# A change to a kernel

A Trainium2 kernel in raw Bass. Each change is traced through the code before it is run; then its result is given, and at the end why.

## The inputs

The reference program's inputs, by name, type and shape:

~~~text
x: float32 [4, 96, 32, 32]
L0_conv_weight: float32 [96, 96, 96]
L0_conv_bias: float32 [96]
L0_conv_mask: float32 [96, 96, 96]
L1_conv_in_proj_w: float32 [384, 96]
L1_conv_conv_w: float32 [192, 1, 3, 3]
L1_conv_conv_b: float32 [192]
L1_conv_x_proj_w: float32 [4, 38, 192]
L1_conv_dt_proj_w: float32 [4, 192, 6]
L1_conv_dt_proj_b: float32 [4, 192]
L1_conv_A_log: float32 [4, 192, 16]
L1_conv_Ds: float32 [4, 192]
L1_conv_ln_g: float32 [192]
L1_conv_ln_b: float32 [192]
L1_conv_c1_w: float32 [384, 192, 1, 1]
L1_conv_c1_b: float32 [384]
L1_conv_bn1_g: float32 [384]
L1_conv_bn1_b: float32 [384]
L1_conv_bn1_m: float32 [384]
L1_conv_bn1_v: float32 [384]
L1_conv_c2_w: float32 [384, 1, 3, 3]
L1_conv_c2_b: float32 [384]
L1_conv_bn2_g: float32 [384]
L1_conv_bn2_b: float32 [384]
L1_conv_bn2_m: float32 [384]
L1_conv_bn2_v: float32 [384]
L1_conv_c3_w: float32 [96, 384, 1, 1]
L1_conv_c3_b: float32 [96]
L1_conv_se1_w: float32 [48, 96]
L1_conv_se1_b: float32 [48]
L1_conv_se2_w: float32 [96, 48]
L1_conv_se2_b: float32 [96]
L2_attn_Wqkv: float32 [96, 288]
L2_attn_bqkv: float32 [288]
L2_attn_Wff: float32 [96, 96]
L2_attn_bff: float32 [96]
L2_ffn_W1: float32 [384, 96]
L2_ffn_b1: float32 [384]
L2_ffn_W2: float32 [96, 384]
L2_ffn_b2: float32 [96]
L3_attn_Wqkv: float32 [96, 288]
L3_attn_bqkv: float32 [288]
L3_attn_Wff: float32 [96, 96]
L3_attn_bff: float32 [96]
L3_ffn_W1: float32 [384, 96]
L3_ffn_b1: float32 [384]
L3_ffn_W2: float32 [96, 384]
L3_ffn_b2: float32 [96]
~~~

## The kernel

This version passes the check below. Parts that the changes do not touch are left out, as marked.

~~~python
from contextlib import ExitStack
import numpy as np
import concourse.bass as bass
from concourse import mybir
ALU = mybir.AluOpType
ACT = mybir.ActivationFunctionType
F32 = mybir.dt.float32
I32 = mybir.dt.int32
BF16 = mybir.dt.bfloat16
F16 = mybir.dt.float16
F8 = mybir.dt.float8e5
AX = mybir.AxisListType.X
NB, C, HW = 4, 96, 32
L = HW * HW
HL = L // 2
PW = HW + 2
E, R, N, K = 192, 6, 16, 4
EB = E - 128
Q = 32
HID = 4 * C
NH, D = 6, C // 6
CH = 128
NCH = L // CH
NT = 2 * K
TURNS = 2 * NCH
ONE_ROW, DS_ROW = N + R, N + R + 2
GN_EPS, LN_EPS, BN_EPS, PHI_EPS = 1e-5, 1e-5, 1e-5, 1e-12
LOG_EXP = "natural_log_exp_and_others"
FLAT = 2.0 ** -26
OFF01 = [[(p // 4, Q + 4 * t + p % 4) for p in range(128)] for t in range(8)]
OFF2 = [[(p // 2, 2 * Q + 2 * t + p % 2) for p in range(128)] for t in range(16)]
DIAG = [[[(Q * j + p // 4, Q * j + (p // 4 + 4 * t + p % 4) % Q) for p in range(128)] for t in range(4)] for j in range(3)]
LAST = [(p, p // Q * Q + (p + Q // 2) % Q) for p in range(C)]
PAIRS = [(OFF01[t], 0) for t in range(8)] + [(OFF2[t], 3) for t in range(16)] \
    + [(DIAG[j][t], j) for j in range(3) for t in range(4)] + [(LAST, 4)]
NPAIR = len(PAIRS)
NRING = 5
NPC = 3
PIECE = [0, 13, 25, NPAIR]
def pair_index():
# ... lines 41 to 44 left out
    for t, (rows, _) in enumerate(PAIRS):
        for p, (a, b) in enumerate(rows):
            c[p, t], d[p, t] = a, b
            key = (min(a, b), max(a, b))
            if key not in seen:
                seen.add(key)
                use[p, t] = True
    assert len(seen) == C * (C + 1) // 2
    return c, d, use
COLS = {}
NCOL = 0
# ... lines 56 to 61 left out
WEIGHTS = [
# ... lines 63 to 71 left out
CONSTS = [
    ("k_grp", (C, C), F32),
    ("k_id", (128, 128), F32), ("k_tri", (128, 256), F32), ("k_ds", (K, 128), F32), ("k_mark", (128, 2), F32), ("k_head", (C, C), F32),
]
EVENTS = """setup_g setup_w setup_dma pair_dma0 pair_dma1 pair_dma2 pair_wt pair_wm wsym x_in out_dma setup xn_zero tc_zero tm_zero t_m pad_zero pad2_zero pad0_zero
# ... lines 77 to 82 left out
 c1_mm c1_act c2_dve c2_act c3_mm t3 se1 se1_r se2 se2_e l1_out
 xt xt_sb ln_st ln_ve ln_rs ln_nm ln_n ga ga_sb xn_tr xn_sb pv pv_sb vk vkm m1 m1s am ams att ao
 b_tr b_x8 up up16 up8 dn dn16 fo res_out fin
 dve_a act_a dve_b act_b dve_c act_c dve_d act_d""".split()
OWN = {"act_a": 1, "act_b": 1, "act_c": 4, "act_d": 1, "dve_a": 8, "dve_b": 21, "dve_c": 30, "dve_d": 32, "s_own": 11 * NT}
PREPARE = 24
ORDERS = {
# ... lines 90 to 116 left out
def order(engine):
    return ORDERS[engine]
SETUP = 16 * (len([n for n, _, _ in WEIGHTS if not n.startswith("pair")]) + len(CONSTS) - 1)
def hybrid_kernel(nc, x_dram, out_dram, pool_dram, y_dram, w, k):
    with ExitStack() as ctx:
        def sb(name, shape, dt=F32):
            return ctx.enter_context(nc.sbuf_tensor(name, shape, dt))
        ev = {n: ctx.enter_context(nc.semaphore(n)) for n in EVENTS}
        pa = ctx.enter_context(nc.psum_tensor("pa", [128, L], F32))
        pb = ctx.enter_context(nc.psum_tensor("pb", [128, L], F32))
        pc = ctx.enter_context(nc.psum_tensor("pc", [128, L], F32))
        px = ctx.enter_context(nc.psum_tensor("px", [128, L], F32))
        ps3 = [pa, pb, pa]
        W = {n: sb(n, [shape[0], shape[1]]) for n, shape, _ in WEIGHTS
             if not n.startswith(("pair", "w_1_", "w_2_", "r_", "w_ds"))}
        KC = {n: sb(n, [shape[0], shape[1]], dt) for n, shape, dt in CONSTS if n != "k_ds"}
# ... lines 133 to 135 left out
        w2q = {2: sb("w2q2", [128, 3 * C], F8), 3: sb("w2q3", [128, 3 * C], F8)}
        wsym = sb("wsym", [128, NPAIR * C])
        cols = W["cols"]
        derived = sb("derived", [128, 64])
# ... lines 140 to 150 left out
        def lay(engine, *streams):
            for c in order(engine):
                next(streams[int(c)], None)
            assert all(next(stream, None) is None for stream in streams), engine
        def run(part):
            for _ in part:
                pass
        def each(*parts, first=0):
            for s in range(first, NB):
                for part in parts:
                    yield from part(s)
        def row(buf, i, rows=128):
            return buf[0:rows, i * L:(i + 1) * L]
        def col(name, i=0, rows=128, base=0):
            o = COLS[name] + i
            return cols[base:base + rows, o:o + 1]
        def img(ap):
            return ap.rearrange("p (h w) -> p h w", w=HW)
        def rows(i, n=1, p=128):
            return arena[0:p, int(i * L):int((i + n) * L)]
        def full(i):
            return rows(i, 1, 128)
        def wh(ap):
            return ap.rearrange("p (h w) -> p w h", w=HW)
        def chunk(buf, c):
            return buf[:, c * CH:(c + 1) * CH]
        z = [rows(0), rows(1, 1, EB)]
        xi = [rows(2), rows(3, 1, EB)]
        xw = [rows(22), rows(21, 1, EB)]
        T_b, T_c = rows(4), (rows(5), rows(25))
        VT = rows(6, 6).rearrange("p (i d e) -> p i d e", i=TURNS, d=2)
        XB = rows(12, 4).rearrange("p (i e) -> p i e", i=TURNS)
        HS = rows(16, 1.5).rearrange("p (c e) -> p c e", c=NCH)
        GM = rows(17.5, 1).rearrange("p (i d l) -> p i d l", i=4, d=2)
        T_m = [[rows(18.5, 1)[:, (2 * t + i) * 2 * CH:(2 * t + i + 1) * 2 * CH] for i in range(2)] for t in range(2)]
        DLT = rows(18.5, 1.5).rearrange("p (i d e) -> p i d e", i=4, d=2)
        Y34, Y34n = (rows(i, 1.5).rearrange("p (c e) -> p c e", c=NCH) for i in (20, 21.5))
        YS = rows(23, 1.5).rearrange("p (c e) -> p c e", c=NCH)
        u = z
        t3 = rows(17.5, 1, C)
        s_x, s_u, s_t, s_D, s_Dp, s_V, s_S, s_a, s_q, s_g = (rows(6 + i) for i in range(10))
        s_h, s_o, s_sum = rows(18.5), rows(17.5), [rows(20), rows(21, 1, EB)]
        s_pick = rows(24.5, 0.5)[:, 0:128]
        yn = [rows(17.5), rows(18.5, 1, EB)]
        xn = rows(12, 1, C)
        dsum, mv, st = tiny[:, 24:40], stats[:, 80:96].rearrange("p (c t) -> p c t", t=2), stats[:, 32:80]
        staged = {"pair_m": rows(4, 4), "pair_wt": rows(8, 4), "pair_mt": rows(12, 4)}
        D_S1, D_B1, D_S2, D_B2, D_DSA, D_DSB, D_NSE2, D_B1Q, D_B2Q, D_EPS, D_SIG, D_AMAX = 0, 3, 6, 9, 12, 13, 14, 15, 21, 23, 24, 25
        D_ONE, D_LN1 = 31, 50
        D_TMP = 32
        def slot(n, rows=128):
            return ring[0:rows, (n % NRING) * L:(n % NRING + 1) * L]
        def pair_part(buf, i):
            return buf[:, PIECE[i] * C:PIECE[i + 1] * C]
        def dcol(i, rows=128):
            return derived[0:rows, i:i + 1]
        PH = HW // 2 + 2
        pads1 = [rows(13, 2)[:, 0:PW * PW].rearrange("p (h w) -> p h w", w=PW),
                 rows(13, 2)[:, PW * PW:PW * PW + PH * PW].rearrange("p (h w) -> p h w", w=PW)]
        pads2 = rows(6, 4)[:, 0:3 * PW * PW].rearrange("p (t h w) -> p t h w", t=3, w=PW)
        def tap(pad, t, n=HW):
            return pad[:, t // 3:t // 3 + n, t % 3:t % 3 + HW]
        def whole(T, h):
            return T[64:128, :].rearrange("p (w h) -> p h w", h=HW)[:, h * HW // 2:(h + 1) * HW // 2, :]
        conv_acc, conv_sig = [rows(15), rows(19.5, 0.5)], [rows(21), rows(24.5, 0.5)]
        c2_acc = [rows(10), rows(11), rows(17.5)]
        C1 = C + 1
        XT = sb("XT", [128, NCH * C])[:, :].rearrange("p (c e) -> p c e", c=NCH)
        XN = sb("XN", [128, NCH * 128])[:, :].rearrange("p (c e) -> p c e", c=NCH)
        wide = sb("wide", [128, 3 * HL + 3 * L // 4])
        XNT, image_out = wide[:, 0:L], wide[0:C, 0:L]
        W["w_ds"], KC["k_ds"] = wide[0:K, 0:E], wide[0:K, HL:HL + 128]
        h16 = [wide[:, m * HL:(m + 1) * HL].bitcast(F16) for m in range(3)]
        h8 = [wide[:, 3 * HL + m * (L // 4):3 * HL + (m + 1) * (L // 4)].bitcast(F8) for m in range(3)]
        y16 = sb("y16", [128, NCH * C // 2])[:, :].bitcast(F16).rearrange("p (c e) -> p c e", c=NCH)
        x8f = sb("x8", [128, L // 4])
        x8 = x8f[:, :].bitcast(F8)
        small = sb("small", [128, 4 * C1])
        ga_sb, pv_sb, vk_sb, a_sb = (small[0:n, i * C1:i * C1 + m] for i, (n, m) in enumerate(((C1, C1), (C1, C), (C, C), (C1, C))))
        a_full = small[:, 3 * C1:3 * C1 + C]
        m1_sb = {i: W[f"w_m{i}"] for i in (2, 3)}
        ln = sb("ln", [128, 96])
        ln_ve, ln_r, ln_t, ln_nb = (ln[:, 8 * i:8 * i + 8] for i in range(4))
        ln_s, ln_mv = ln[:, 32:80], ln[:, 80:96].rearrange("p (c t) -> p c t", t=2)
        p3 = pad0.rearrange("p (h w) -> p h w", w=PW)
        P23 = [pc[:, 0:HL], pc[:, HL:L]]
        P0 = [px[:, 0:HL], px[:, HL:L]]
        halves = [(h, slice(h * HL, (h + 1) * HL)) for h in range(2)]
        g_tiny = {"g0": tiny[0:C, 16:23], "g1": tiny[0:C, 0:7]}
        block = ctx.enter_context(nc.Block())
        @block.sync
        def _(sp):
            def load(s):
                sp.dma_start(x0[s % 2][:, :], x_dram[bass.ds(s, 1), :, :].rearrange("a c l -> (a c) l")).then_inc(ev["x_in"], 16)
            load(0)
            sp.dma_start(KC["k_grp"][:, :], k["k_grp"][:, :]).then_inc(ev["setup_g"], 16)
            def pool_rows(at, *steps):
                return bass.AP(tensor=pool_dram.tensor, offset=at * L, ap=[*steps, [1, L]])
            def spread(s):
                sp.wait_ge(ev["pooled"], s + 1)
                for j in range(3):
                    for again in range(2):
                        sp.dma_start(pool_dram[j, again * Q:(again + 1) * Q, :], pooled[j * Q:(j + 1) * Q, :]) \
                            .then_inc(ev["pool_out"], 16)
                sp.wait_ge(ev["pool_out"], (s + 1) * 6 * 16)
                if s:
                    sp.wait_ge(ev["l0_out"], s * 2)
                for j in range(3):
                    sp.dma_start(row(rep, j), pool_rows(2 * Q * j, [L, Q], [0, 4])).then_inc(ev["rep_in"], 16)
                for j in range(2):
                    half = row(rep, 3)[2 * Q * j:2 * Q * (j + 1), :]
                    sp.dma_start(half, pool_rows(2 * Q * j, [L, Q], [0, 2])).then_inc(ev["rep_in"], 16)
                for n in range(NPAIR):
                    m = s * NPAIR + n
                    if m >= NRING:
                        sp.wait_ge(ev["pair_mm"], m - NRING + 1)
                    if n < 8:
                        src = pool_rows(2 * Q + 4 * n, [0, Q], [L, 4])
                    elif n < 24:
                        src = pool_rows(4 * Q + 2 * (n - 8), [0, 2 * Q], [L, 2])
                    elif n < 36:
                        src = pool_rows(2 * Q * ((n - 24) // 4) + 4 * ((n - 24) % 4), [L, Q], [L, 4])
                    else:
                        src = pool_rows(Q // 2, [2 * Q * L, 3], [L, Q])
                    sp.dma_start(slot(m, len(PAIRS[n][0])), src).then_inc(ev[f"ring{m % NRING}"], 16)
            spread(0)
            sp.wait_ge(ev["setup"], 1)
            load(1)
            for s in range(1, NB):
                spread(s)
                if s + 1 < NB:
                    sp.wait_ge(ev["xt"], 2 * s)
                    load(s + 1)
            sp.wait_ge(ev["out_dma"], NB * 16)
        @block.tensor
        def _(pe):
            mm = nc.tensor.matmul
            def group_norm(g, s):
                if g == "g0" and s:
                    pe.wait_ge(ev["tb_wh"], s * 2)
                    pe.wait_ge(ev["tc_sb"], s * 2)
                pe.wait_ge(ev[g + "_sum"], s + 1)
                p, t = px, g_tiny[g]
                mm(p[0:C, 0:1], KC["k_grp"][:, :], t[:, 0:1], start=True, stop=True).then_inc(ev[g + "_mean"], 1)
                yield "in"
                pe.wait_ge(ev[g + "_sq"], s + 1)
                mm(p[0:C, 1:2], KC["k_grp"][:, :], t[:, 2:3], start=True, stop=True).then_inc(ev[g + "_var"], 1)
                yield "in"
            def layer0(s):
# ... lines 300 to 302 left out
                for t in range(NPAIR):
                    n = s * NPAIR + t
                    if s == 0 and t in PIECE:
                        pe.wait_ge(ev["wsym"], PIECE.index(t) + 1)
                    pe.wait_ge(ev["pair_pp"], n + 1)
                    for h, cs in halves:
                        k = len(PAIRS[t][0])
                        last = mm(px[0:C, cs], wsym[0:k, t * C:(t + 1) * C], slot(n)[0:k, cs],
                                  start=(t == 0), stop=(t == NPAIR - 1), skip_group_check=True)
                    last.then_inc(ev["pair_mm"], 1)
                    if n == PREPARE:
                        pe.wait_ge(ev["amax_in"], 1)
                        pe.transpose(pa[0:1, 0:128], derived[:, D_AMAX:D_AMAX + 1], KC["k_id"][:, :]).then_inc(ev["amax_tr"], 1)
                        mm(pb[:, 0:E], KC["k_ds"][:, :], W["w_ds"][:, :], start=True, stop=True).then_inc(ev["ds_row"], 1)
                    yield "layer0"
            def layer1_in(s):
# ... lines 319 to 321 left out
                def project(i, m):
                    if i:
                        pe.wait_ge(ev["in_copied"], s * 4 + i)
                    for h, cs in halves:
                        last = mm(px[0:m, cs], W["w_in"][:, i * 128:i * 128 + m], full(12)[:, cs], start=True, stop=True)
                    last.then_inc(ev["inproj"], 1)
                if s:
# ... lines 329 to 339 left out
                for h, cs in halves:
                    for t in range(2):
                        if h:
                            pe.wait_ge(ev[("tb_wh", "tc_sb")[t]], s * 2 + 1)
                        mm(P0[t], W["w_xp"][:, t * 128:(t + 1) * 128], xi[0][:, cs], start=True, stop=False)
                        mm(P0[t], W["w_xp"][:, 256 + t * 128:256 + (t + 1) * 128], full(3)[:, cs],
                           start=False, stop=True).then_inc(ev["proj"], 1)
                    yield "proj"
            def layer1_scan(s):
                for i in range(TURNS):
                    turn, n = i // NCH, s * TURNS + i
                    p, q = pa[:, i % 2 * HL:i % 2 * HL + 256], pb[:, i % 2 * HL:i % 2 * HL + 2 * E + 128]
                    if i >= 2:
                        pe.wait_ge(ev["d_xb"], n - 1)
# ... lines 354 to 362 left out
                    m = (128, EB)[turn]
                    pe.transpose(p[:, 0:128], chunk(xA, i % NCH), KC["k_id"][:, :])
                    pe.transpose(p[:, 128:128 + m], chunk(xB, i % NCH), KC["k_id"][0:m, 0:m]).then_inc(ev["d_tr"], 1)
                    yield "dt"
                    if i >= 2:
                        pe.wait_ge(ev["d_ex"], n - 1)
                    if turn == 0:
                        pe.transpose(q[:, 2 * E:2 * E + 128], chunk(T_b, i), KC["k_id"][:, :])
                    mm(q[:, 0:2 * E], chunk(T_b, i % NCH), W["w_dt"][:, turn * 2 * E:(turn + 1) * 2 * E], start=True, stop=True).then_inc(ev["d_mm"], 1)
                    yield "dt"
                pe.wait_ge(ev["d_ex"], s * TURNS + TURNS)
                mm(pb[0:1, 0:TURNS], KC["k_tri"][:, 127:128], dsum, start=True, stop=True).then_inc(ev["ds_sum"], 1)
                hp = pb[:, HL:HL + E]
                for k in range(NCH - 1):
                    for odd in range(2):
# ... lines 378 to 382 left out
                        for turn in range(2):
                            d, i = 2 * turn + odd, turn * NCH + c
                            last = mm(hp[Q * d:Q * d + Q, :], XB[:, i, E + Q * odd:E + Q * odd + Q], VT[:, i, odd, :],
                                      start=(k == 0), stop=True, skip_group_check=True)
                        last.then_inc(ev["h_mm"], 1)
                        yield "hs"
                def gram(q):
                    turn, c = 1 - q // NCH, q % NCH
                    pe.wait_ge(ev["t_m"], 2 * (s * TURNS + q + 1))
                    if q >= 2:
                        pe.wait_ge(ev["w_gm"], s * TURNS + q - 1)
                    o = q % 2 * HL
                    mm(pa[:, o:o + 2 * CH], chunk(T_b, c), T_m[turn][q % 2], start=True, stop=True).then_inc(ev["w_g"], 1)
                gram(0)
                if s == 0:
# ... lines 398 to 400 left out
                for q in range(TURNS):
# ... lines 402 to 406 left out
                    if q >= 2:
                        done = q - 1
                        pe.wait_ge(ev["w_o"], s * NCH + min(done, NCH))
                        if done > NCH:
                            pe.wait_ge(ev["n_o"], s * NCH + done - NCH)
                    g, o = GM[:, q % 4, :, :], q % 2 * HL
                    y = pb[:, o:o + E]
                    mm(y, g[:, 0, :], VT[:, turn * NCH + c, 0, :], start=True, stop=False)
                    mm(y, chunk(T_c[turn], c), HS[:, c, :], start=False, stop=False)
                    mm(y, g[:, 1, :], VT[:, turn * NCH + c, 1, :], start=False, stop=True).then_inc(ev["w_y"], 1)
                    yield "wh" if turn else "nat"
                    if q == NCH - 1:
                        yield "turn"
            def full_scan(s):
                for j in range(NT):
                    d, e, m = j // 2, (0, 128)[j % 2], (128, EB)[j % 2]
                    g = slice(64 * (d // 2), 64 * (d // 2) + 64)
                    for h, cs in halves:
                        last = mm(pa[0:m, cs], W["w_dt"][g, d // 2 * 2 * E + d % 2 * E + e:d // 2 * 2 * E + d % 2 * E + e + m], T_b[g, cs], start=True, stop=True)
                    last.then_inc(ev["s_mm"], 1)
                    pe.wait_ge(ev["s_dv"], s * NT + j + 1)
                    with pe.Fori(0, N) as n:
                        at = s * NT * N + j * N + n
                        pe.wait_ge(ev["s_sel"], at + 1)
                        for p, t in ((pa, T_b), (pb, T_c[d // 2])):
                            for h, cs in halves:
                                last = mm(p[:, cs], s_pick, t[:, cs], start=True, stop=True)
                        last.then_inc(ev["s_bc"], 1)
                    pe.wait_ge(ev["s_acc"], s * NT + j + 1)
                pe.wait_ge(ev["s_ys"], s + 1)
                for c in range(NCH):
                    if c >= 2:
                        pe.wait_ge(ev["s_out"], s * NCH + c - 1)
                    o = c % 2 * HL
                    pe.transpose(pa[:, o:o + 128], chunk(s_sum[0], c), KC["k_id"][:, :])
                    pe.transpose(pa[:, o + 128:o + E], chunk(s_sum[1], c), KC["k_id"][0:EB, 0:EB]).then_inc(ev["s_tr"], 1)
            def layer1_out(s):
                yield "ln"
                for c in range(NCH):
                    pe.wait_ge(ev["lm_n"], s * NCH + c + 1)
                    pe.transpose(chunk(pa, c), YS[:, c, 0:128], KC["k_id"][:, :])
                    last = pe.transpose(chunk(pb[0:EB, :], c), YS[:, c, 128:E], KC["k_id"][:, :])
                    if c % 4 == 3:
                        last.then_inc(ev["lm_tr"], 1)
                    if c % 2:
                        yield "ln"
                for m in range(3):
                    if m == 2:
                        pe.wait_ge(ev["c1_act"], s * 3 + 1)
                    for h, cs in halves:
                        if m == 0:
                            pe.wait_ge(ev["lm_u"], s * 2 + h + 1)
                        mm(ps3[m][:, cs], W["w_c1"][:, m * 128:(m + 1) * 128], u[0][:, cs], start=True, stop=False)
                        last = mm(ps3[m][:, cs], W["w_c1"][:, 384 + m * 128:384 + (m + 1) * 128], full(1)[:, cs],
                                  start=False, stop=True)
                    last.then_inc(ev["c1_mm"], 1)
                    yield "c1"
            def layer1_end(s):
                if s:
                    pe.wait_ge(ev["fin"], 2 * s)
                for m in range(3):
                    pe.wait_ge(ev["c2_act"], s * 3 + m + 1)
                    for h in range(2):
                        last = mm(P23[h][0:C, :], W["w_c3"][:, m * C:(m + 1) * C], c2_acc[m][:, h * HL:(h + 1) * HL],
                                  start=(m == 0), stop=(m == 2), skip_group_check=True)
                    if m < 2:
                        yield "c3"
                last.then_inc(ev["c3_mm"], 1)
                yield "se"
                pe.wait_ge(ev["t3"], s + 1)
                mm(pc[0:48, 0:1], W["w_se1"][:, :], tiny[0:C, 9:10], start=True, stop=True).then_inc(ev["se1"], 1)
                yield "se"
                pe.wait_ge(ev["se1_r"], s + 1)
                mm(pc[0:C, HL:HL + 1], W["w_se2"][:, :], tiny[0:48, 10:11], start=True, stop=True).then_inc(ev["se2"], 1)
                yield "se"
            def attention(i, s):
                k, wait = 2 * s + i - 2, pe.wait_ge
                yield "l23"
                for c in range(NCH):
                    wait(ev["ln_n"], 16 * k + c + 1)
                    mm(P23[0][0:C1, 0:C1], XN[:, c, 0:C1], XN[:, c, 0:C1], start=(c == 0), stop=(c == NCH - 1))\
                        .then_inc(ev["ga"], 1)
                    if c % 2:
                        yield "l23"
                for c in range(4, NCH):
                    last = pe.transpose(chunk(P23[1], c - 4), XN[:, c, :], KC["k_id"][:, :])
                last.then_inc(ev["xn_tr"], 1)
                yield "l23"
                wait(ev["ga_sb"], k + 1)
                for c in range(4):
                    last = pe.transpose(chunk(P23[0], c), XN[:, c, :], KC["k_id"][:, :])
                last.then_inc(ev["xn_tr"], 1)
                wait(ev["xn_sb"], 2 * k + 1)
                mm(P23[1][0:C1, 0:C], ga_sb, W[f"w_v{i}"][:, :], start=True, stop=True).then_inc(ev["pv"], 1)
                yield "l23"
                wait(ev["pv_sb"], k + 1)
                mm(P23[1][0:C, 128:128 + C], pv_sb, W[f"w_k{i}"][:, :], start=True, stop=True).then_inc(ev["vk"], 1)
                yield "l23"
                wait(ev["vkm"], k + 1)
                mm(P23[1][0:C, 256:256 + C], vk_sb, W[f"w_ff{i}"][:, :], start=True, stop=True).then_inc(ev["m1"], 1)
                yield "l23"
                wait(ev["m1s"], k + 1)
                mm(P23[1][0:C1, 384:384 + C], W[f"w_q{i}"][:, :], m1_sb[i][:, :], start=True, stop=True).then_inc(ev["am"], 1)
                yield "l23"
                wait(ev["ams"], k + 1)
                wait(ev["xn_sb"], 2 * k + 2)
                for c in range(NCH):
                    last = mm(P23[c // 4][:, c % 4 * C:c % 4 * C + C], chunk(XNT, c), a_full, start=True, stop=True)
                    if c % 4 == 3:
                        last.then_inc(ev["att"], 1)
                        yield "l23"
            def feed_forward(i, s):
                k, wait = 2 * s + i - 2, pe.wait_ge
                yield "l23"
                for c in range(NCH):
                    wait(ev["ln_n"], 16 * k + 8 + c + 1)
                    last = pe.transpose(chunk(P23[c // 4][0:C, :], c % 4), XN[:, c, 0:C], KC["k_id"][:, :])
                    if c % 4 == 3:
                        last.then_inc(ev["b_tr"], 1)
                    if c % 2:
                        yield "l23"
                wait(ev["b_x8"], 2 * k + 2)
                for m in range(3):
                    for h, cs in halves:
                        if m:
                            yield "l23"
                            wait(ev["up16"], 6 * k + 2 * m + h - 1)
                        mm(P23[h], w1q[i][:, m * 128:(m + 1) * 128], x8[:, cs], start=True, stop=True).then_inc(ev["up"], 1)
                    yield "l23"
                wait(ev["up8"], 3 * k + 3)
                for c in range(NCH):
                    for m in range(3):
                        last = mm(P23[c // 4][:, c % 4 * C:c % 4 * C + C], chunk(h8[m], c), w2q[i][:, m * C:(m + 1) * C],
                                  start=(m == 0), stop=(m == 2))
                    if c % 4 == 3:
                        last.then_inc(ev["dn"], 1)
                        yield "l23"
            def layers23(s):
                pe.wait_ge(ev["l1_out"], s + 1)
                if s:
                    pe.wait_ge(ev["fin"], 2 * s)
                for c in range(NCH):
                    last = pe.transpose(P23[c // 4][:, c % 4 * C:c % 4 * C + C], chunk(x0[s % 2], c), KC["k_id"][0:C, 0:C])
                    if c % 4 == 3:
                        last.then_inc(ev["xt"], 1)
                yield "l23"
                for i in (2, 3):
                    yield from attention(i, s)
                    yield from feed_forward(i, s)
                for c in range(NCH):
                    if c % 4 == 0:
                        pe.wait_ge(ev["fo"], 4 * s + 2 + c // 4 + 1)
                    last = pe.transpose(chunk(P23[c // 4][0:C, :], c % 4), XT[:, c, :], KC["k_id"][:, :])
                    if c % 4 == 3:
                        last.then_inc(ev["res_out"], 1)
                yield "l23"
            def layer1_choose(s):
                pe.wait_ge(ev["flag"], s + 1)
                flat = pe.value_load(flag_i[0:1, 0:1], min_val=0, max_val=1)
                with pe.If(flat):
                    pe.sem_inc(ev["s_mm"], NT)
                    pe.sem_inc(ev["s_bc"], NT * N)
                    pe.sem_inc(ev["s_tr"], NCH)
                with pe.Else():
                    full_scan(s)
                yield "choose"
            pe.wait_ge(ev["setup_g"], 16)
            run(layer0(0))
            pe.wait_ge(ev["setup_w"], SETUP)
            pe.wait_ge(ev["setup"], 1)
            lay("pe", each(layer1_in, layer1_scan, layer1_choose), each(layer1_out, layer1_end), each(layers23), each(layer0, first=1))
        @block.scalar
        def _(act):
            fn = nc.scalar.activation
            own_a = Chain(act, ev["act_a"], OWN["act_a"])
            own = Chain(act, ev["act_b"], OWN["act_b"])
            own_d = Chain(act, ev["act_d"], OWN["act_d"])
            own_c = Chain(act, ev["act_c"], OWN["act_c"])
            def group_norm(g, s, x, junk, own):
                t = g_tiny[g]
                yield "in"
                act.wait_ge(ev[g + "_nm"], s + 1)
                fn(junk, x, ACT.Square, bias=t[:, 1:2], accum_out=t[:, 2:3]).then_inc(ev[g + "_sq"], 1)
                yield "in"
                act.wait_ge(ev[g + "_ve"], s + 1)
                own(fn(t[:, 4:5], t[:, 3:4], ACT.Ln), s)
                fn(t[:, 4:5], t[:, 4:5], ACT.Exp, scale=-0.5).then_inc(ev[g + "_rs"], 1)
                yield "in"
            def token_norm(j, s):
                yield "l23"
                act.wait_ge(ev["ln_ve"], j + 1)
                own_c(fn(ln_r, ln_ve, ACT.Ln), s)
                fn(ln_r, ln_r, ACT.Exp, scale=-0.5).then_inc(ev["ln_rs"], 1)
                yield "l23"
                act.wait_ge(ev["ln_nm"], j + 1)
                for c in range(NCH):
                    fn(XN[:, c, 0:C], XT[:, c, :], ACT.Identity, scale=ln_r[:, c:c + 1], bias=ln_nb[:, c:c + 1]).then_inc(ev["ln_n"], 1)
                    if c % 2:
                        yield "l23"
            def layer0(s):
                own_a.start()
                yield from group_norm("g0", s, x0[s % 2][:, :], pooled[:, :], own_a)
                for _ in range(5 + 2 + NPAIR + 1):
                    yield "layer0"
                own_a.end()
            def layer1_in(s):
# ... lines 613 to 617 left out
                act.wait_ge(ev["inproj"], s * 4 + 1)
                fn(pads1[0][:, 1:1 + HW, 1:1 + HW], img(px[:, :]), ACT.Copy).then_inc(ev["in_copied"], 1)
                yield "in"
                act.wait_ge(ev["inproj"], s * 4 + 2)
                n = (PH - 1) * HW
                fn(pads1[1][0:64, 1:PH, 1:1 + HW], img(px[0:64, 0:n]), ACT.Copy)
                fn(pads1[1][64:128, 0:PH - 1, 1:1 + HW], img(px[64:128, L - n:L]), ACT.Copy).then_inc(ev["in_copied"], 1)
                yield "in"
                act.wait_ge(ev["conv"], s * 2 + 1)
# ... lines 627 to 631 left out
                for i in range(2):
                    if s:
                        act.wait_ge(ev["c1_mm"], s * 3)
                    act.wait_ge(ev["inproj"], s * 4 + 3 + i)
                    fn(z[i], px[0:(128, EB)[i], :], ACT.Copy).then_inc(ev["in_copied"], 1)
                    yield "in"
                for h, cs in halves:
                    act.wait_ge(ev["proj"], s * 4 + 2 * h + 1)
                    fn(T_b[0:64, cs], P0[0][0:64, :], ACT.Identity, bias=KC["k_mark"][0:64, 0:1]).then_inc(ev["tb_nat"], 1)
                    fn(whole(T_b, h), img(P0[0][64:128, :]), ACT.Identity, bias=KC["k_mark"][64:128, 0:1]).then_inc(ev["tb_wh"], 1)
                    yield "proj"
            def layer1_scan(s):
                for i in range(TURNS):
                    n = s * TURNS + i
                    act.wait_ge(ev["d_tr"], n + 1)
                    fn(XB[:, i, 0:E], pa[:, i % 2 * HL:i % 2 * HL + E], ACT.Copy).then_inc(ev["d_xb"], 1)
                    yield "dt"
                    act.wait_ge(ev["d_mm"], n + 1)
                    if i < NCH:
                        both = pb[:, i % 2 * HL + 2 * E:i % 2 * HL + 2 * E + 128]
                        fn(XB[:, i:TURNS:NCH, E:256], both.rearrange("p (t n) -> p t n", t=2), ACT.Copy)
                    if i >= 4:
                        act.wait_ge(ev["d_v"], n - 3)
                    fn(DLT[:, i % 4, :, :], pb[:, i % 2 * HL:i % 2 * HL + 2 * E].rearrange("p (d e) -> p d e", d=2), ACT.Exp,
                       accum_out=dsum[:, i:i + 1]).then_inc(ev["d_ex"], 1)
                    yield "dt"
                hp = pb[:, HL:HL + E]
                for k in range(NCH - 1):
                    for odd in range(2):
# ... lines 661 to 666 left out
                def store(c):
                    act.wait_ge(ev["w_o"], s * NCH + c + 1)
                    to = y_dram.rearrange("(h w) e -> w h e", w=HW)
                    act.dma_start(to[4 * c:4 * c + 4, :, :], Y34[:, c, :]).then_inc(ev["y_out"], 16)
                for c in range(NCH):
                    act.wait_ge(ev["w_y"], s * TURNS + c + 1)
                    fn(Y34[:, c, :], pb[:, c % 2 * HL:c % 2 * HL + E], ACT.Copy).then_inc(ev["w_o"], 1)
                    if c:
                        store(c - 1)
# ... lines 676 to 679 left out
                for h in range(2):
                    part = y_dram[h * HL:(h + 1) * HL, :].rearrange("(c p) e -> p c e", p=CH)
                    act.dma_start(Y34n[:, 4 * h:4 * h + 4, :], part).then_inc(ev["y_in"], 16)
                yield "nat"
            def full_scan(s):
# ... lines 685 to 702 left out
                for c in range(NCH):
                    act.wait_ge(ev["s_tr"], s * NCH + c + 1)
                    fn(YS[:, c, :], pa[:, c % 2 * HL:c % 2 * HL + E], ACT.Copy).then_inc(ev["s_out"], 1)
                nc.scalar.preload_act_table_set(LOG_EXP)
            def layer1_out(s):
# ... lines 708 to 729 left out
            def layer1_end(s):
                yield "se"
                act.wait_ge(ev["c3_mm"], s + 1)
                fn(t3, pc[0:C, :], ACT.Identity, bias=col("c3_b", 0, C), accum_out=tiny[0:C, 9:10]).then_inc(ev["t3"], 1)
                yield "se"
                act.wait_ge(ev["se1"], s + 1)
                fn(tiny[0:48, 10:11], pc[0:48, 0:1], ACT.Relu, scale=1.0 / L, bias=col("se1_b", 0, 48)).then_inc(ev["se1_r"], 1)
                yield "se"
                act.wait_ge(ev["se2"], s + 1)
                fn(tiny[0:C, 11:12], pc[0:C, HL:HL + 1], ACT.Exp, scale=-1.0, bias=dcol(D_NSE2, C)).then_inc(ev["se2_e"], 1)
                yield "se"
            def attention(i, s):
                k, wait = 2 * s + i - 2, act.wait_ge
                yield from token_norm(2 * k, s)
                yield "l23"
                wait(ev["ga"], NCH * k + NCH)
                fn(ga_sb, P23[0][0:C1, 0:C1], ACT.Copy).then_inc(ev["ga_sb"], 1)
                yield "l23"
                wait(ev["pv"], k + 1)
                fn(pv_sb, P23[1][0:C1, 0:C], ACT.Copy).then_inc(ev["pv_sb"], 1)
                yield "l23"
                wait(ev["m1"], k + 1)
                fn(m1_sb[i][0:C, :], P23[1][0:C, 256:256 + C], ACT.Copy).then_inc(ev["m1s"], 1)
                yield "l23"
                wait(ev["am"], k + 1)
                fn(a_sb, P23[1][0:C1, 384:384 + C], ACT.Copy).then_inc(ev["ams"], 1)
                yield "l23"
            def feed_forward(i, s):
                k = 2 * s + i - 2
                yield from token_norm(2 * k + 1, s)
                yield "l23"
                for m in range(3):
                    for h, cs in halves:
                        act.wait_ge(ev["up"], 6 * k + 2 * m + h + 1)
                        fn(h16[m][:, cs], P23[h], ACT.Copy).then_inc(ev["up16"], 1)
                        yield "l23"
                for h in range(2):
                    act.wait_ge(ev["dn"], 2 * k + h + 1)
                    fn(y16[:, 4 * h:4 * h + 4, :], P23[h][:, 0:4 * C].rearrange("p (c e) -> p c e", c=4), ACT.Copy).then_inc(ev["dn16"], 1)
                yield "l23"
# ... lines 770 to 788 left out
            def bring_pairs(i):
                for dst, name in ((wsym, "pair_w"), *((b, n) for n, b in staged.items())):
                    act.dma_start(pair_part(dst, i), pair_part(w[name], i)).then_inc(ev[f"pair_dma{i}"], 16)
            def bring_rest():
                for n in W:
                    act.dma_start(W[n][:, :], w[n][:, :]).then_inc(ev["setup_w"], 16)
                for n, _, _ in CONSTS:
                    if n != "k_grp":
                        act.dma_start(KC[n][:, :], k[n][:, :]).then_inc(ev["setup_w"], 16)
                for i in (2, 3):
                    act.dma_start(b2r[i][:, :], w[f"r_b2_{i}"].broadcast_to([128, C])).then_inc(ev["setup_w"], 16)
                    act.dma_start(x0[1][:, (i - 2) * HID:(i - 1) * HID], w[f"w_1_{i}"][:, :]).then_inc(ev["setup_w"], 16)
                    act.dma_start(z[0][:, (i - 2) * 3 * C:(i - 1) * 3 * C], w[f"w_2_{i}"][:, :]).then_inc(ev["setup_w"], 16)
# ... lines 802 to 830 left out
        def _(dve):
# ... lines 832 to 838 left out
            def newton(own, s, out, first, square, value, part):
                own(v.tensor_tensor(square, square, value, mul), s)
                yield part
                own(v.tensor_scalar(square, square, -0.5, 1.5, mul, add), s)
                yield part
                own(v.tensor_tensor(out, first, square, mul), s)
                yield part
            def group_norm(g, s, x, out, scale, own):
                p, t = px, g_tiny[g]
                v.reduce_sum(t[:, 0:1], x, AX).then_inc(ev[g + "_sum"], 1)
                yield "in"
# ... lines 850 to 864 left out
            def token_norm(j, s):
                for c in range(NCH):
                    last = v.bn_stats(out=ln_s[:, 6 * c:6 * c + 6], in_=XT[:, c, :])
                    if c == 3:
                        yield "l23"
                last.then_inc(ev["ln_st"], 1)
                yield "l23"
                dve.wait_ge(ev["ln_st"], j + 1)
                for c in range(NCH):
                    last = v.bn_aggr(out=ln_mv[:, c, :], in_=ln_s[:, 6 * c:6 * c + 6])
                own_c(last, s)
                v.tensor_scalar(ln_ve, ln_mv[:, :, 1], LN_EPS, None, add).then_inc(ev["ln_ve"], 1)
                yield "l23"
                dve.wait_ge(ev["ln_rs"], j + 1)
                own_c(v.tensor_tensor(ln_t, ln_r, ln_r, mul), s)
                own_c(v.tensor_tensor(ln_t, ln_t, ln_ve, mul), s)
                own_c(v.tensor_scalar(ln_t, ln_t, -0.5, 1.5, mul, add), s)
                own_c(v.tensor_tensor(ln_r, ln_r, ln_t, mul), s)
                v.scalar_tensor_tensor(ln_nb, ln_mv[:, :, 0], -1.0, ln_r, mul, mul).then_inc(ev["ln_nm"], 1)
                yield "l23"
            def layer0(s):
# ... lines 886 to 913 left out
                for h, cs in halves:
                    v.scalar_tensor_tensor(x0[s % 2][:, cs], px[0:C, cs], col("bias0", 0, C), x0[s % 2][:, cs], add, add) \
                        .then_inc(ev["l0_out"], 1)
                yield "layer0"
                own_a.end()
            def depthwise(own, s, acc, pad, n, i, name, done, part):
                for t in range(9):
                    src, w = tap(pad, t, n), col(name, 9 * i + t)
                    if t == 0:
                        ins = v.tensor_scalar(img(acc), src, w, None, mul)
                    else:
                        ins = v.scalar_tensor_tensor(img(acc), src, w, img(acc), mul, add)
                    if t < 8:
                        own(ins, s)
                    else:
                        ins.then_inc(ev[done], 1)
                    yield part
            def layer1_in(s):
# ... lines 932 to 948 left out
                for h, cs in halves:
                    dve.wait_ge(ev["proj"], s * 4 + 2 * h + 2)
                    v.tensor_scalar(T_c[0][0:64, cs], P0[1][0:64, :], KC["k_mark"][0:64, 1:2], None, add)
                    v.tensor_scalar(whole(T_c[1], h), img(P0[1][64:128, :]), KC["k_mark"][64:128, 1:2], None, add).then_inc(ev["tc_sb"], 1)
                    yield "proj"
                    if h == 0:
                        yield "proj"
            def layer1_scan(s):
                yield "dt"
                def masked(q):
                    dve.wait_ge(ev["w_g"], s * TURNS + q + 1)
                    if q >= 4:
                        dve.wait_ge(ev["w_y"], s * TURNS + q - 3)
                    o = q % 2 * HL
                    v.tensor_tensor(GM[:, q % 4, :, :], pa[:, o:o + 2 * CH].rearrange("p (d l) -> p d l", d=2),
                                    KC["k_tri"][:, :].rearrange("p (d l) -> p d l", d=2), mul).then_inc(ev["w_gm"], 1)
                dve.wait_ge(ev["ds_sum"], s + 1)
                v.reduce_sum(flag_f[0:1, 0:1], pb[0:1, 0:TURNS], AX).then_inc(ev["ds_red"], 1)
# ... lines 967 to 971 left out
                def natural(c):
                    dve.wait_ge(ev["w_y"], s * TURNS + NCH + c + 1)
                    if c % 4 == 0:
                        dve.wait_ge(ev["y_in"], s * 32 + 32)
                    o = c % 2 * HL
                    v.tensor_tensor(YS[:, c, :], pb[:, o:o + E], Y34n[:, c, :], add).then_inc(ev["n_o"], 1)
                for q in range(1, TURNS):
# ... lines 979 to 989 left out
            def full_scan(s):
                one.start()
                for j in range(NT):
# ... lines 993 to 1017 left out
                    with dve.Fori(0, N) as k:
                        at = s * NT * N + j * N + k
                        v.tensor_copy(s_pick, KC["k_id"][:, bass.ds(k + Q * d, 1)].broadcast_to([128, 128]))
                        v.tensor_scalar(tiny[:, 12:13], cols[:, bass.ds(k + (COLS["A_log"] + j * N), 1)], -1.0, None, mul) \
                            .then_inc(ev["s_sel"], 1)
# ... lines 1023 to 1083 left out
            def layer1_end(s):
                yield "se"
                dve.wait_ge(ev["se2_e"], s + 1)
                own_d(v.tensor_scalar(tiny[0:C, 11:12], tiny[0:C, 11:12], 1.0, None, add), s)
                own_d(v.reciprocal(tiny[0:C, 11:12], tiny[0:C, 11:12]), s)
                own_d(v.tensor_scalar(tiny[0:C, 11:12], tiny[0:C, 11:12], 1.0, None, add), s)
                v.scalar_tensor_tensor(x0[s % 2][:, :], t3, tiny[0:C, 11:12], x0[s % 2][:, :], mul, add).then_inc(ev["l1_out"], 1)
                own_d.end()
                yield "se"
            def attention(i, s):
                k, wait = 2 * s + i - 2, dve.wait_ge
                if i == 2:
                    wait(ev["xt_sb"], 2 * s + 2)
                else:
                    wait(ev["fo"], 2 * k)
                yield from token_norm(2 * k, s)
                yield "l23"
                if s and i == 2:
                    wait(ev["out_dma"], s * 16)
                wait(ev["xn_tr"], 2 * k + 1)
                v.tensor_copy(XNT[:, HL:L], P23[1]).then_inc(ev["xn_sb"], 1)
                yield "l23"
                wait(ev["xn_tr"], 2 * k + 2)
                v.tensor_copy(XNT[:, 0:HL], P23[0]).then_inc(ev["xn_sb"], 1)
                yield "l23"
                wait(ev["vk"], k + 1)
                v.tensor_tensor(vk_sb, P23[1][0:C, 128:128 + C], KC["k_head"][:, :], mul).then_inc(ev["vkm"], 1)
                yield "l23"
                for h in range(2):
                    wait(ev["att"], 2 * k + h + 1)
                    part = XT[:, 4 * h:4 * h + 4, :]
                    v.tensor_tensor(part, P23[h][:, 0:4 * C].rearrange("p (c e) -> p c e", c=4), part, add).then_inc(ev["ao"], 1)
                    yield "l23"
            def feed_forward(i, s):
                k, wait = 2 * s + i - 2, dve.wait_ge
                wait(ev["ao"], 2 * k + 2)
                yield from token_norm(2 * k + 1, s)
                yield "l23"
                for h, cs in halves:
                    wait(ev["b_tr"], 2 * k + h + 1)
                    v.tensor_copy(x8[0:C, cs], P23[h][0:C, :], saturate=False).then_inc(ev["b_x8"], 1)
                    yield "l23"
                for m in range(3):
                    wait(ev["up16"], 6 * k + 2 * m + 2)
                    own_c(v.tensor_scalar(h16[m], h16[m], dcol(D_B1Q + 3 * (i - 2) + m), 0.0, add, ALU.max), s)
                    v.tensor_copy(h8[m], h16[m], saturate=False).then_inc(ev["up8"], 1)
                    yield "l23"
                bias = b2r[i][:, :].rearrange("p (c e) -> p c e", c=1).broadcast_to([128, 4, C])
                for h in range(2):
                    wait(ev["dn16"], 2 * k + h + 1)
                    y, part = y16[:, 4 * h:4 * h + 4, :], XT[:, 4 * h:4 * h + 4, :]
                    own_c(v.tensor_tensor(y, y, bias, add), s)
                    v.tensor_tensor(part, part, y, add).then_inc(ev["fo"], 1)
                    yield "l23"
# ... lines 1138 to 1153 left out
                    def three(n):
                        return cols[:, COLS[n]:COLS[n] + 3]
# ... lines 1156 to 1187 left out
            def symmetric(i):
                dve.wait_ge(ev[f"pair_dma{i}"], 64)
                v.tensor_tensor(pair_part(wsym, i), pair_part(wsym, i), pair_part(staged["pair_m"], i), mul).then_inc(ev["pair_wm"], 1)
                dve.wait_ge(ev["pair_wm"], i + 1)
                dve.wait_ge(ev["pair_wt"], i + 1)
                v.tensor_tensor(pair_part(wsym, i), pair_part(wsym, i), pair_part(staged["pair_wt"], i), add).then_inc(ev["wsym"], 1)
            def layer1_choose(s):
                dve.wait_ge(ev["flag"], s + 1)
# ... lines 1196 to 1206 left out
            def layers23(s):
                own_c.start()
                yield "l23"
                for i in (2, 3):
                    yield from attention(i, s)
                    yield from feed_forward(i, s)
                yield "l23"
                own_c.end()
# ... lines 1215 to 1217 left out
        def _(pool):
            g = nc.gpsimd
            def wh_copy(s):
                for i in range(2):
                    pool.wait_ge(ev["xi_done"], s * 3 + 1 + 2 * i)
                    if i == 0:
                        pool.wait_ge(ev["inproj"], s * 4 + 4)
                    g.tensor_copy(xw[i].rearrange("p (w h) -> p w h", h=HW), wh(xi[i])).then_inc(ev["x_wh"], 1)
            def edge():
                g.memset(p3[:, 0:PW:PW - 1, :], 0.0).then_inc(ev["pad0_zero"], 1)
                g.memset(p3[:, 1:1 + HW, 0:PW:PW - 1], 0.0).then_inc(ev["pad0_zero"], 1)
# ... lines 1229 to 1233 left out
            pool.wait_ge(ev["setup"], 1)
            pool.wait_ge(ev["wsym"], NPC)
            g.memset(T_c[0][64:128, :], 0.0).then_inc(ev["tc_zero"], 1)
            g.memset(T_c[1][0:64, :], 0.0).then_inc(ev["tc_zero"], 1)
            pool.wait_ge(ev["tc_zero"], 2)
            g.memset(rows(13, 2), 0.0).then_inc(ev["pad_zero"], 1)
            wh_copy(0)
            for s in range(NB):
                if s + 1 < NB:
                    pool.wait_ge(ev["pair_pp"], (s + 1) * NPAIR)
                    edge()
# ... lines 1245 to 1268 left out
                pool.wait_ge(ev["lm_st"], s + 1)
                if s + 1 < NB:
                    g.memset(full(12)[C:128, :], 0.0).then_inc(ev["xn_zero"], 1)
                    pool.wait_ge(ev["xn_zero"], s + 1)
                    g.memset(rows(13, 2), 0.0).then_inc(ev["pad_zero"], 1)
                g.memset(rows(6, 4)[:, 0:3 * PW * PW], 0.0).then_inc(ev["pad2_zero"], 1)
                if s + 1 < NB:
                    wh_copy(s + 1)
class Chain:
    def __init__(self, engine, sem, per):
        self.engine, self.sem, self.per, self.k, self.base = engine, sem, per, 0, 0
    def k0(self, ins):
        ins.then_inc(self.sem, 1)
        self.base += 1
        self.engine.wait_ge(self.sem, self.base)
    def start(self):
        self.k = 0
    def __call__(self, ins, s):
        ins.then_inc(self.sem, 1)
        self.k += 1
        self.engine.wait_ge(self.sem, s * self.per + self.base + self.k)
    def end(self):
        assert self.k == self.per, (self.k, self.per)
def build(nc):
    x = nc.dram_tensor("x_dram", (NB, C, L), F32, kind="ExternalInput").ap()
    w = {n: nc.dram_tensor(n + "_dram", shape, dt, kind="ExternalInput").ap() for n, shape, dt in WEIGHTS}
    k = {n: nc.dram_tensor(n + "_dram", shape, dt, kind="ExternalInput").ap() for n, shape, dt in CONSTS}
    out = nc.dram_tensor("out_dram", (NB, C, L), F32, kind="ExternalOutput").ap()
    y = nc.dram_tensor("y_dram", (L, E), F32, kind="Internal").ap()
    pooled = nc.dram_tensor("pool_dram", (3, 2 * Q, L), F32, kind="Internal").ap()
    hybrid_kernel(nc, x, out, pooled, y, w, k)
def constants():
    f = np.float32
    grp = np.arange(C) // 3
    return {
        "k_grp": np.where(grp[:, None] == grp[None, :], -1.0 / (3 * L), 0.0).astype(f),
        "k_id": np.eye(128, dtype=f),
        "k_tri": np.concatenate([np.triu(np.ones((128, 128), f)), np.tril(np.ones((128, 128), f))], axis=1),
        "k_ds": np.tile((np.arange(128) == DS_ROW).astype(f), (K, 1)),
        "k_mark": np.stack([np.arange(128) % Q == ONE_ROW, np.arange(128) == DS_ROW], axis=1).astype(f),
        "k_head": np.where(np.arange(C)[:, None] // D == np.arange(C)[None, :] // D, D ** -0.5, 0.0).astype(f),
    }
# ... lines 1311 to 1314 left out
    def put(name, a, at=0, base=0):
        a = np.asarray(a, f).reshape(a.shape[0], -1)
        o = COLS[name] + at
        cols[base:base + a.shape[0], o:o + a.shape[1]] = a
    def put_ab(name, a, n=1):
        put(name, a[:128])
        for b in (0, 64):
            put(name, a[128:], n, b)
    def put_m(name, a, n=1):
        for m in range(3):
            put(name, a[128 * m:128 * (m + 1)], n * m)
# ... lines 1326 to 1384 left out
def kernel(**inputs):
    import concourse.bacc as bacc
    from concourse.bass_utils import run_bass_kernel_spmd
    inputs = {n: np.asarray(a) for n, a in inputs.items()}
    nc = bacc.Bacc("TRN2", target_bir_lowering=False, num_devices=1)
    build(nc)
    arrays = {"x": inputs["x"].reshape(NB, C, L), **layout(inputs), **constants()}
    arrays = {n + "_dram": np.ascontiguousarray(a) for n, a in arrays.items()}
    r = run_bass_kernel_spmd(nc, [arrays], core_ids=[0])
    return r.results[0]["out_dram"].reshape(NB, C, HW, HW)
~~~

## The check

Each version is built for the chip and then run in the instruction-level simulator with its race detector on. The run must end, and the outputs must be finite and agree with the reference within bounds. A version can fail by a data race, a semaphore race, a deadlock, NaN or inf, wrong values, a read of memory that it has not written, or a refusal by the build. The simulator fills memory that was never written with NaN and refuses most reads of bytes that still belong to an earlier tile. The race detector takes semaphore waits and drains, with what follows from them, as order. Queue order serves between TensorE's matmuls and transposes, except in the row-tile case below; on another engine it does not order a compute instruction's write after an earlier compute instruction's read, whatever the distance. It also counts as data races, when nothing orders them, two engines on one PSUM bank and 32-partition quadrant, reads included; two matmuls from different row tiles of one tiling mode into one bank and quadrant; and two Pool instructions in which different Q7 cores both read or both write the same 16 partitions, the cores being counted from each operand's start partition. A wait on an engine's compute instruction covers its earlier compute instructions. Most reads of SBUF or PSUM bytes last written under another tensor's name are refused, padding included.

## Change 1, to the kernel above

~~~diff
--- before.py
+++ after.py
@@ -235,6 +235,7 @@
         p3 = pad0.rearrange("p (h w) -> p h w", w=PW)
         P23 = [pc[:, 0:HL], pc[:, HL:L]]
         P0 = [px[:, 0:HL], px[:, HL:L]]
+        filler, fill_id = KC["k_tri"][:, :].bitcast(BF16), KC["k_id"][:, :].bitcast(BF16)
         halves = [(h, slice(h * HL, (h + 1) * HL)) for h in range(2)]
         g_tiny = {"g0": tiny[0:C, 16:23], "g1": tiny[0:C, 0:7]}
         block = ctx.enter_context(nc.Block())
@@ -479,9 +480,20 @@
                 pe.wait_ge(ev["se1_r"], s + 1)
                 mm(pc[0:C, HL:HL + 1], W["w_se2"][:, :], tiny[0:48, 10:11], start=True, stop=True).then_inc(ev["se2"], 1)
                 yield "se"
+            def fill(s, n):
+                if s == NB - 1:
+                    for _ in range(n):
+                        mm(px[:, 0:HL], fill_id[:, 0:128], filler[:, 0:HL], start=True, stop=True)
+            def fill_norm(s, j):
+                if s == NB - 1:
+                    fill(s, 9)
+                    for step, n in (("ln_st", 6), ("ln_ve", 4), ("ln_rs", 4), ("ln_nm", 3)):
+                        pe.wait_ge(ev[step], j + 1)
+                        fill(s, n)
             def attention(i, s):
                 k, wait = 2 * s + i - 2, pe.wait_ge
                 yield "l23"
+                fill_norm(s, 2 * k)
                 for c in range(NCH):
                     wait(ev["ln_n"], 16 * k + c + 1)
                     mm(P23[0][0:C1, 0:C1], XN[:, c, 0:C1], XN[:, c, 0:C1], start=(c == 0), stop=(c == NCH - 1))\
@@ -499,15 +511,19 @@
                 wait(ev["xn_sb"], 2 * k + 1)
                 mm(P23[1][0:C1, 0:C], ga_sb, W[f"w_v{i}"][:, :], start=True, stop=True).then_inc(ev["pv"], 1)
                 yield "l23"
+                fill(s, 2)
                 wait(ev["pv_sb"], k + 1)
                 mm(P23[1][0:C, 128:128 + C], pv_sb, W[f"w_k{i}"][:, :], start=True, stop=True).then_inc(ev["vk"], 1)
                 yield "l23"
+                fill(s, 2)
                 wait(ev["vkm"], k + 1)
                 mm(P23[1][0:C, 256:256 + C], vk_sb, W[f"w_ff{i}"][:, :], start=True, stop=True).then_inc(ev["m1"], 1)
                 yield "l23"
+                fill(s, 2)
                 wait(ev["m1s"], k + 1)
                 mm(P23[1][0:C1, 384:384 + C], W[f"w_q{i}"][:, :], m1_sb[i][:, :], start=True, stop=True).then_inc(ev["am"], 1)
                 yield "l23"
+                fill(s, 2)
                 wait(ev["ams"], k + 1)
                 wait(ev["xn_sb"], 2 * k + 2)
                 for c in range(NCH):
@@ -518,6 +534,7 @@
             def feed_forward(i, s):
                 k, wait = 2 * s + i - 2, pe.wait_ge
                 yield "l23"
+                fill_norm(s, 2 * k + 1)
                 for c in range(NCH):
                     wait(ev["ln_n"], 16 * k + 8 + c + 1)
                     last = pe.transpose(chunk(P23[c // 4][0:C, :], c % 4), XN[:, c, 0:C], KC["k_id"][:, :])
@@ -525,14 +542,19 @@
                         last.then_inc(ev["b_tr"], 1)
                     if c % 2:
                         yield "l23"
+                fill(s, 4)
                 wait(ev["b_x8"], 2 * k + 2)
                 for m in range(3):
                     for h, cs in halves:
                         if m:
                             yield "l23"
+                            fill(s, 1)
                             wait(ev["up16"], 6 * k + 2 * m + h - 1)
                         mm(P23[h], w1q[i][:, m * 128:(m + 1) * 128], x8[:, cs], start=True, stop=True).then_inc(ev["up"], 1)
                     yield "l23"
+                fill(s, 4)
+                wait(ev["up8"], 3 * k + 2)
+                fill(s, 4)
                 wait(ev["up8"], 3 * k + 3)
                 for c in range(NCH):
                     for m in range(3):
~~~

### Trace

1. The diff, hunk by hunk.
 - Setup: two SBUF views, `filler` (`k_tri` as BF16) and `fill_id` (`k_id` as BF16).
 - New `fill(s, n)`: at `s == NB - 1`, n matmuls into `px[:, 0:HL]`, with no increment. New `fill_norm(s, j)`: fills plus PE waits on `ln_st`, `ln_ve`, `ln_rs`, `ln_nm`.
 - `attention`: `fill_norm(s, 2 * k)` after the first yield, and `fill(s, 2)` before the waits on `pv_sb`, `vkm`, `m1s`, `ams`.
 - `feed_forward`: `fill_norm(s, 2 * k + 1)`, `fill(s, 4)` before `b_x8`, `fill(s, 1)` before each `up16` wait, and before the down product four fills, a wait `up8 >= 3k+2`, and four more.

2. Operand shapes. `k_tri` is (128, 256) F32, so its BF16 view is [128, 512]; `filler[:, 0:HL]` takes 512 columns. `k_id` is (128, 128) F32, giving a [128, 256] view, of which `fill_id[:, 0:128]` is the first half. With K = 128, M = 128, N = 512, the output is `px[:, 0:512]` F32, that is 2048 bytes, exactly one bank. The Trainium skill's PSUM page limits a matmul to one 2 KiB bank with fp32 output, and this meets it. Both operands are BF16 in SBUF with unit step. The `.bitcast` on a sliced tensor is a form the kernel already uses, as in `wide[:, m * HL:(m + 1) * HL].bitcast(F16)`. No memory is allocated, so no space sum is needed.

3. Are those bytes written, and finite? `bring_rest` loads every constant except `k_grp` with an increment of `setup_w`, `k_id` and `k_tri` included, both over their full shapes. PE executes `pe.wait_ge(ev["setup_w"], SETUP)` before `lay("pe", ...)`, and every fill lies inside `lay`. The views keep the tensors `k_tri` and `k_id`, so the bytes are read under the name that wrote them. A fp32 1.0 is 0x3F800000, whose halves as BF16 are 0.0 and 1.0; a fp32 0.0 gives two zeros. Each product sum is therefore finite. Printed accesses to both constants after the load are reads only.

4. Does `px` still hold live data when a fill runs? `fill` acts only at s = 3. `layers23(3)` begins with `pe.wait_ge(ev["l1_out"], s + 1)`, that is 4, before any fill. The printed PE users of `px` are `group_norm`, `layer0` and `layer1_in`, including `P0`. `layer0` and `layer1_in` for s = 3 have all been consumed by then, because `l1_out` number 4 is produced from `t3` and x0 of that sample. `each(layer0, first=1)` stops at s = 3, so no sample 4 exists to use `px` later. `layer1_out` writes `ps3 = [pa, pb, pa]`; `layer1_end` and `layers23` use `pc` through `P23`. No printed later instruction reads the fill's output.

5. Can a ScalarE or VectorE read of `px` run beside a fill? The last printed ScalarE readers are the `T_b` copies from `P0[0]`, with `tb_wh`. On ScalarE they precede `layer1_end(3)`, whose last activation increments `se2_e`. VectorE then waits `se2_e >= 4` and its `scalar_tensor_tensor` increments `l1_out`, which PE awaits. So the chain is ScalarE `T_b` read, `se2_e`, `l1_out`, fill. The `T_c` copies from `P0[1]` are earlier VectorE instructions, covered by the same `l1_out`. The `l0_out` reads of `px[0:C, cs]` for s = 3 update the x0 that the final `l1_out` op builds upon, so they come earlier on VectorE too. The undisclosed halves of `layer1_in`, `group_norm` and ScalarE's `layers23` are partly left out and not guessed at; nothing printed leaves a `px` reader unordered.

6. Could a bank be shared with the real work? `pa`, `pb`, `pc`, `px` are each [128, 1024] F32, two banks apiece, eight in all. Fills land in `px`'s first bank, while `layers23` reads and writes both of `pc`'s banks. The two sets are disjoint, so ScalarE evacuating `P23[0]` while a fill runs meets no collision.

7. PE against PE: a run of nine fills overwrites the same bank. The PSUM page says matmuls start and complete in program order, so writes land in issue order. Every fill contracts over all 128 rows, so no second row tile is involved. Each has `start=True, stop=True`, which clears written-bits in `px`'s bank only; an open accumulation in `pc`, such as the `ga` product over c, is in another bank. Earlier `px` groups ended with `stop=True`.

8. The added norm waits, first trip: s = 3, i = 2, so k = 2*3 + 2 - 2 = 6 and j = 12. PE waits `ln_st`, `ln_ve`, `ln_rs`, `ln_nm` each at 13. VectorE and ScalarE use the same thresholds: `dve.wait_ge(ev["ln_st"], j + 1)`, `act.wait_ge(ev["ln_ve"], j + 1)` and so on. One increment per norm and four norms per sample give 12 before s = 3, so 13 is reachable. Next: j = 13 (threshold 14), then k = 7 with j = 14, and last j = 15, threshold 16 = 4 * NB. The counts end exactly there.

9. Can these waits deadlock PE? The segment already held `wait(ev["ln_n"], 16 * k + c + 1)` at c = 0, and `ln_n` follows ScalarE's wait on `ln_nm`, which follows `ln_rs`, `ln_ve` and `ln_st`. All four new waits are implied by the next existing one in the same segment, with no yield between. What feeds `ln_st` 13 is `xt_sb`, fed by PE's `xt` transposes, before the yield. For j = 13 VectorE needs `ao`, fed by `att`; for j = 14, `fo` 14, fed by `dn`; each is earlier in PE's order. No cycle appears.

10. The `up8` wait. At k = 6, thresholds are 20 then 21; at k = 7, 23 then 24. VectorE increments `up8` once per m, so 3k+2 is m = 1 and 3k+3 is m = 2. For m = 2 it needs `up16` 6k+6, from ScalarE after `up` 6k+6; PE has issued all six up products before either wait. The weaker wait precedes the existing stronger one, so it cannot hang.

11. Is there a semaphore race? `ln_st`, `ln_ve`, `ln_nm` and `up8` rise only on VectorE, `ln_rs` only on ScalarE, one at a time in that engine's order, and nothing printed clears them. Norm j + 1 cannot be counted before PE passes norm j, since it needs `ao` or `fo`. The second `up8` may arrive before the first wait runs, but it comes from the same engine after the first, so value 3k+2 still implies m = 1.

12. Laying. `fill` and `fill_norm` contain no `yield`, so they are ordinary calls that issue at once, and the number of "l23" tokens is unchanged; `lay`'s final assertion is unaffected. `fill` sits after `yield "l23"` and before `wait(ev["up16"], ...)` only when m > 0. `mm`, `NB` and both views are in scope. No fill sits between an instruction and its `.then_inc`, so each `last` still names its own matmul.

13. Weighing. No fault has followed from the printed lines. The riskiest new access is the fill's write to `px[:, 0:HL]` after ScalarE's and VectorE's `P0` reads; `pe.wait_ge(ev["l1_out"], s + 1)` at the head of `layers23`, reached through `se2_e`, closes it. Values in the real path are untouched. The forecast is that the version passes, the remaining doubt being an unseen `px` use.

Verdict before the run: it passes the check (chance of passing: 94 in 100).

### Result

The version passed the check. It also gave the right result on a Trainium2 chip.

## Why change 1 passed

A near version produced NaN or inf:

~~~text
NonfiniteError: wsym has 7 nan elements, 0.042724609375%
~~~

From that version to this one:

~~~diff
--- before.py
+++ after.py
@@ -236,5 +236,5 @@
         P23 = [pc[:, 0:HL], pc[:, HL:L]]
         P0 = [px[:, 0:HL], px[:, HL:L]]
-        filler = wsym[:, :].bitcast(BF16)
+        filler, fill_id = KC["k_tri"][:, :].bitcast(BF16), KC["k_id"][:, :].bitcast(BF16)
         halves = [(h, slice(h * HL, (h + 1) * HL)) for h in range(2)]
         g_tiny = {"g0": tiny[0:C, 16:23], "g1": tiny[0:C, 0:7]}
@@ -484,9 +484,9 @@
                 if s == NB - 1:
                     for _ in range(n):
-                        mm(px[:, 0:HL], filler[:, 0:128], filler[:, 128:128 + HL], start=True, stop=True)
+                        mm(px[:, 0:HL], fill_id[:, 0:128], filler[:, 0:HL], start=True, stop=True)
             def fill_norm(s, j):
                 if s == NB - 1:
-                    fill(s, 5)
-                    for step, n in (("ln_st", 4), ("ln_ve", 2), ("ln_rs", 4), ("ln_nm", 2)):
+                    fill(s, 9)
+                    for step, n in (("ln_st", 6), ("ln_ve", 4), ("ln_rs", 4), ("ln_nm", 3)):
                         pe.wait_ge(ev[step], j + 1)
                         fill(s, n)
@@ -512,17 +512,17 @@
                 mm(P23[1][0:C1, 0:C], ga_sb, W[f"w_v{i}"][:, :], start=True, stop=True).then_inc(ev["pv"], 1)
                 yield "l23"
-                fill(s, 1)
+                fill(s, 2)
                 wait(ev["pv_sb"], k + 1)
                 mm(P23[1][0:C, 128:128 + C], pv_sb, W[f"w_k{i}"][:, :], start=True, stop=True).then_inc(ev["vk"], 1)
                 yield "l23"
-                fill(s, 1)
+                fill(s, 2)
                 wait(ev["vkm"], k + 1)
                 mm(P23[1][0:C, 256:256 + C], vk_sb, W[f"w_ff{i}"][:, :], start=True, stop=True).then_inc(ev["m1"], 1)
                 yield "l23"
-                fill(s, 1)
+                fill(s, 2)
                 wait(ev["m1s"], k + 1)
                 mm(P23[1][0:C1, 384:384 + C], W[f"w_q{i}"][:, :], m1_sb[i][:, :], start=True, stop=True).then_inc(ev["am"], 1)
                 yield "l23"
-                fill(s, 1)
+                fill(s, 2)
                 wait(ev["ams"], k + 1)
                 wait(ev["xn_sb"], 2 * k + 2)
@@ -543,5 +543,5 @@
                     if c % 2:
                         yield "l23"
-                fill(s, 2)
+                fill(s, 4)
                 wait(ev["b_x8"], 2 * k + 2)
                 for m in range(3):
@@ -553,5 +553,5 @@
                         mm(P23[h], w1q[i][:, m * 128:(m + 1) * 128], x8[:, cs], start=True, stop=True).then_inc(ev["up"], 1)
                     yield "l23"
-                fill(s, 3)
+                fill(s, 4)
                 wait(ev["up8"], 3 * k + 2)
                 fill(s, 4)
~~~

The riskiest choice is what the fills multiply. Reading float32 storage as BF16 splits each value into two 16-bit halves, and the low half holds mantissa bits that can form a NaN pattern. The change takes both operands from constants: `filler, fill_id = KC["k_tri"][:, :].bitcast(BF16), KC["k_id"][:, :].bitcast(BF16)`. `constants()` builds them from `np.triu`, `np.tril` and `np.eye`, so every float32 word is 0.0 or 1.0 (0x3F800000), and every BF16 half is 0.0 or 1.0.

The near version used `filler = wsym[:, :].bitcast(BF16)`, over computed pair weights. Its message counts 7 NaN elements as 0.042724609375%, which makes 16384 elements in all, or 128 × 128. That matches its stationary operand `filler[:, 0:128]`; the moving operand would have 65536. The float32 `wsym` had served as finite matmul weights; likely it is low halves, reinterpreted, that became NaN. The message names `wsym`, an operand of the fill, and NaN is one of the check's failures, so that version failed although no printed later line reads the fill's output.

The rule comes from the check and the message; the bit layout follows from the code's dtypes. The write to `px[:, 0:HL]` is kept behind earlier readers by `pe.wait_ge(ev["l1_out"], s + 1)`, and `px` shares no bank with `pc`.

The trace in hindsight. The forecast was right. Step 3 decided it: the halves of 0x3F800000 and of zero are finite BF16 values, the property the near version lacked. Steps 4 to 6 close the `px` risk as far as the printed lines go. Recounted: 13 to 16 for the norm waits, 20, 21, 23 and 24 for `up8`, eight banks in four tensors. Step 5 left the unprinted parts of `layer1_in`, `group_norm` and ScalarE's `layers23` open, and step 9 took `xt_sb` to follow the `xt` transposes though its producer is left out. The simulator pass settles that its detector found no unordered access to `px` and that the waits do not hang there; the chip run gave the right result as well.

To carry over. When filler matmuls read float32 storage through a BF16 bitcast, check that every 16-bit half is finite, not just every float32 value, even if nothing reads the product.
